# A change to a kernel

A Trainium2 kernel in raw Bass. Each change is traced through the code before it is run; then its result is given, and at the end why.

## The inputs

The reference program's inputs, by name, type and shape:

~~~text
x: float32 [4, 1024, 1024]
fside_BxSxS_0: float32 [4, 1024, 1024]
cond_512: float32 [4, 256]
L0_cond_w: float32 [1024]
L0_cond_u: float32 [1024]
L0_ffn_workspace: float32 [16, 1024]
L0_ffn_compete_w: float32 [16, 1024]
L0_ffn_compete_b: float32 [16]
L0_ffn_write_w: float32 [1024, 1024]
L0_ffn_write_b: float32 [1024]
L0_ffn_in_proj_w: float32 [3072, 1024]
L0_ffn_in_proj_b: float32 [3072]
L0_ffn_out_proj_w: float32 [1024, 1024]
L0_ffn_out_proj_b: float32 [1024]
L0_ffn_ig_w: float32 [1, 1024]
L0_ffn_ig_b: float32 [1]
L0_ffn_norm_pre_w: float32 [1024]
L0_ffn_norm_post_w: float32 [1024]
~~~

## The kernel

This version passes the check below. Parts that the changes do not touch are left out, as marked.

~~~python
import concourse.bass as bass
from concourse import mybir
from contextlib import ExitStack
fp32 = mybir.dt.float32
bf16 = mybir.dt.bfloat16
ALU = mybir.AluOpType
ACT = mybir.ActivationFunctionType
AXX = mybir.AxisListType.X
AXXY = mybir.AxisListType.XY
P = 128
B, T, C = 4, 1024, 1024
TD = 256
S, K = 16, 4
H = C // 64
NC = C // P
# ... lines 16 to 18 left out
HP = H // 2
Q = 4
TQ = T // Q
# ... lines 22 to 26 left out
def wait(eng, sem, count):
    if not (isinstance(count, int) and count <= 0):
        eng.wait_ge(sem, count)
# ... lines 30 to 40 left out
def build(nc, xT, kT, x, cond, w_cols, u_cols, work_t, cw_cols, npre_cols, npost_cols, cb_col, wr_T, wr_b, wq, wk_T,
          wv_T, bq_cols, bk_cols, bv_cols, wo_T, wo_b, npost, out):
    with ExitStack() as ctx:
        def sb(name, shape, dt=fp32):
            return ctx.enter_context(nc.sbuf_tensor(name, shape, dt))
        def sem(name):
            return ctx.enter_context(nc.semaphore(name))
# ... lines 48 to 50 left out
        xn_d = [nc.dram_tensor(f"x{t}_natural_scratch", [2 * B * T, C // 2], fp32).ap() for t in range(2)]
        rows_in = [sem(f"rows_in_{k}") for k in range(K)]
        xn_out = [[[sem(f"x{t}_natural_out_{pr}_{p}") for p in range(2)] for pr in range(2)] for t in range(2)]
        fold_ps, top_ok, idx_ok, sel_ok, e4_ok, w4_ok, xb_ok = (
            sem(v) for v in ("fold_ps", "top", "index", "sel", "e4", "w4", "Xb"))
# ... lines 56 to 78 left out
        def cut(at, n):
            return work[:, at:at + n]
# ... lines 81 to 88 left out
        weights = {"wr": (wr_T, [W0[:, 1024 * a:1024 * a + 1024] for a in range(8)]),
# ... lines 90 to 93 left out
        w_in = [[sem(f"weights_in_{i}_{a}") for a in range(8)] for i in range(3)]
        w_place = {"wr": 0, "wk": 1, "wv": 2, "wq": 0, "wo": 1}
        w_count = {"wr": (16, 48), "wk": (16, 48), "wv": (16, 32), "wq": (32, 64), "wo": (32, 64)}
        early = [(v, a) for v in ("wr", "wk", "wv") for a in range(8)]
        def send_weights(sp, v, a):
            sp.dma_start(weights[v][1][a], weights[v][0][:, a, :]).then_inc(w_in[w_place[v]][a], 16)
        def natural_stored(eng, t, m):
            if m >= 0:
                eng.wait_ge(xn_out[t][m // 16][m % 2], 16 * (m % 16 // 2 + 1))
        banks = [ctx.enter_context(nc.psum_tensor(f"bank{i}", [P, 2 * 512], fp32)) for i in range(4)]
# ... lines 104 to 107 left out
        cin = sem("const_in")
        c_id = sem("const_ident")
        c_dve = sem("const_dve")
        c_act = sem("const_act")
        hc_base, hc_dup, hc_in = (sem(f"head_const_{v}") for v in ("base", "dup", "in"))
# ... lines 113 to 123 left out
        def constants_sp(sp):
            sp.dma_start(kbuf[0], kT[0, :, :]).then_inc(k_in[0], 16)
            sp.dma_start(condb.rearrange("p (b d) -> p b d", b=B),
                         cond.rearrange("(o b) d -> o b d", o=1).broadcast_to([P, B, TD])).then_inc(cin, 16)
# ... lines 128 to 134 left out
        def constants_pool(pool):
# ... lines 136 to 141 left out
            for q in range(Q):
                nc.gpsimd.affine_select(out=fold[:], in_=fold[:], compare_op=ALU.not_equal, fill=1.0,
                                        base=-32 * q, pattern=[[0, 2], [-1, S]], channel_multiplier=1).then_inc(c_id, 1)
                pool.wait_ge(c_id, 5 + q)
        def constants_dve(dve):
# ... lines 147 to 166 left out
            half = small[:, 16:20].rearrange("p (b o) -> p b o", o=1).broadcast_to([P, B, NC])
# ... lines 168 to 174 left out
        def head_constants_dve(dve):
# ... lines 176 to 179 left out
            nc.vector.tensor_reduce(base[:, 0:1], quarters[:, :, S:32], AXXY, ALU.add).then_inc(hc_base, 1)
            dve.wait_ge(hc_base, B + 1)
            nc.vector.tensor_tensor(base[:, 0:1], base[:, 0:1], base[:, 1:2], ALU.add).then_inc(hc_dup, 1)
            for h in range(2):
                nc.vector.tensor_copy(dup[:, :, h, :], quarters[:, :, 0:S]).then_inc(hc_dup, 1)
            nc.vector.tensor_reduce(sumq[:, 0:32], ident[:].rearrange("p (q r) -> p r q", q=Q), AXX, ALU.add)\
                .then_inc(hc_base, 1)
            dve.wait_ge(hc_base, B + 2)
# ... lines 188 to 214 left out
        def stage_sem(held, name):
            if name not in held:
                held[name] = sem(name)
            return held[name]
        def fold_logits(pr, done):
            for q in range(Q):
                for b in (2 * pr, 2 * pr + 1):
                    last = nc.tensor.matmul(fold_to[pr][32 * b:32 * b + 32, q * TQ:(q + 1) * TQ], dup[:, q, :, :],
                                            lgacc[:, b, :], start=True, stop=True, skip_group_check=True)
            last.then_inc(done, 1)
# ... lines 225 to 230 left out
        def top_index(dve, t, pr, logit):
# ... lines 232 to 239 left out
            nc.vector.tensor_scalar(top8[h, 8:12], top8[h, 0:4], cbcol[h, :], None, ALU.add).then_inc(sel_ok, 1)
# ... lines 241 to 263 left out
        def sum_rows(dve, t, pr, k):
# ... lines 265 to 270 left out
            else:
                dve.wait_ge(xb_ok, 2 * K * t + K * pr + k)
                nc.vector.scalar_tensor_tensor(Xb[h, :], rowsG[k][h, :], top8[h, 8 + k:9 + k], Xb[h, :],
                                               ALU.mult, ALU.add).then_inc(xb_ok, 1)
        x0_out = sem("x0_out")
# ... lines 276 to 284 left out
        with nc.Block() as block:
            @block.sync
            def _(sp):
                def store_natural(n):
                    b, c = n // NC, n % NC
                    wait(sp, nat_ev, n + 1)
                    rows = xn_d[0].rearrange("(b u p h) c -> b h p u c", b=B, u=NC, h=2)
# ... lines 292 to 294 left out
                for n in range(NT):
# ... lines 296 to 300 left out
                    if n == 3:
                        sp.dma_start(npb, npost.rearrange("(o c) -> o c", o=1).broadcast_to([P, C])).then_inc(hc_in, 16)
# ... lines 303 to 322 left out
            def _(act):
                nc.scalar.preload_act_table_set("natural_log_exp_and_others")
                constants_act(act)
                for i in range(NT + 3):
# ... lines 327 to 335 left out
                    if 0 <= i - 3 < NT:
# ... lines 337 to 341 left out
                        nc.scalar.activation(nst[n % 2], ps_nat[:, :], ACT.Copy).then_inc(nat_ev, 1)
# ... lines 343 to 379 left out
            def _(dve):
                constants_dve(dve)
                def half(dst, src, d, done, x, y):
                    nc.vector.scalar_tensor_tensor(dst[:, x], src[:, y], d, src[:, x], ALU.mult, ALU.add)\
                        .then_inc(done, 1)
                def forward(v, d2, done):
                    nc.vector.tensor_tensor_scan(v[:, od], d2, v[:, od], 0.0, ALU.mult, ALU.add).then_inc(done, 1)
                def backward(v, d2, done):
                    back = v[:, ev][:, ::-1]
                    nc.vector.tensor_tensor_scan(back, d2, back, 0.0, ALU.mult, ALU.add).then_inc(done, 1)
# ... lines 390 to 446 left out
            def _(pool):
# ... lines 448 to 465 left out
                for i in range(1, NT + 2):
# ... lines 467 to 469 left out
                    if i > 1:
# ... lines 471 to 474 left out
                        nc.gpsimd.tensor_tensor(den[n % 2], den[n % 2], rbuf[n % 3], ALU.add).then_inc(s_ok, 1)
# ... lines 476 to 480 left out
            def _(pe):
                pe.wait_ge(c_id, 8)
                def add(ps, w, v, at, start):
                    n = v.shape[-1]
                    return nc.tensor.matmul(ps[:, at:at + n], w, v, start=start, stop=not start,
                                            skip_group_check=True)
                for n in range(NT + 1):
# ... lines 488 to 493 left out
                    if n > 0:
                        g = gfv[1 - p]
                        wait(pe, gfv_ok, 2 * n)
                        add(ps_num, ident[:], g[:, ev], 0, False)
                        add(ps_num, ident[:], g[:, od], HT, False)
                        add(ps_num, diag[1 - p], g[:, HT:T - 1], 1, False)
                        add(ps_num, diag[1 - p], g[:, 1:HT], HT, False).then_inc(num_ok, 1)
                    if n < NT:
# ... lines 502 to 504 left out
                        add(ps_den, ident[:], gfk[:, ev], 0, True)
                        add(ps_den, ident[:], gfk[:, od], HT, True)
                        add(ps_den, diag[p], gfk[:, HT:T - 1], 1, False)
                        add(ps_den, diag[p], gfk[:, 1:HT], HT, False).then_inc(sumk_ok, 1)
                    if n > 0:
                        wait(pe, x0_ok, n)
                        wait(pe, nat_ev, n - 1)
                        for tc in range(NC):
                            last = nc.tensor.transpose(ps_nat[:, tc * P:(tc + 1) * P], x0T[:, tc * P:(tc + 1) * P],
                                                       ident[:])
                        last.then_inc(nat_ok, 1)
                    if n < NT:
                        wait(pe, euv_ok, n + 1)
                        wait(pe, x0_ok, n)
                        add(ps_num, ident[:], euv[p][:, ev], 0, True)
                        add(ps_num, ident[:], euv[p][:, od], HT, True).then_inc(euv_used, 1)
                    if n > 0:
# ... lines 522 to 525 left out
                        for ps, w, v in ((ps_lg, cwz[:, c, :], x0T), (ps_ss, sumsq_w[:], den[1 - p])):
                            for q in range(Q):
                                last = nc.tensor.matmul(ps[32 * q:32 * q + 32, :], w, v[:, q * TQ:(q + 1) * TQ],
                                                        start=(c == 0 and ps is ps_lg), stop=(c == NC - 1),
                                                        skip_group_check=True)
                        last.then_inc(lg_ok, 1)
        CH = C // 2
        XbT, t1, tsum, natk, natv, wsT = (
            [cut(28672 + 512 * i + 256 * pr, 256) for pr in range(2)] for i in range(6))
# ... lines 535 to 545 stand in the diff
        obias = lgT
        xTb = [cut(36864 + 1024 * p, 1024).rearrange("p (c t) -> p c t", c=NC) for p in range(2)]
        xT_in = [sem("xT_in_even"), sem("xT_in_odd")]
        xr = [cut(45184 + 1024 * p, C) for p in range(2)]
        xr_in = [sem("xr_in_even"), sem("xr_in_odd")]
        xn_tiles = [v.rearrange("(m p h) c -> m p (h c)", m=NT, h=2) for v in xn_d]
# ... lines 552 to 559 left out
        def head(t):
            def hsem(name):
                return stage_sem(head_sems, f"head_{name}")
            c_in, st_s = hsem("constants_in"), hsem("bias_out")
            sc_ps = stage_sem(tail_sems, "tail_scores_ps")
            xbt_ps, xbt_ok, wr_ps, t1_ok, t2_ok = (hsem(x) for x in ("XbT_ps", "XbT", "write_ps", "t1", "t2"))
            ssq_ok, ln_ok, rs_ok, ws_ok, wst_ps = (hsem(x) for x in ("ssq", "ln", "rstd", "ws", "wsT_ps"))
# ... lines 567 to 573 stand in the diff
                eng.wait_ge(w_in[w_place[v]][a], w_count[v][t])
            def of_pair(v, pr):
                return v[:, 256 * pr:256 * pr + 256]
            def prod(i):
                return banks[(0, 3)[i % 2]]
# ... lines 579 to 589 stand in the diff
            with nc.Block() as block:
                @block.sync
                def _(sp):
                    for q in range(Q):
                        sp.dma_start(wbb[32 * q:32 * q + 32, :], wr_b[TQ * q:TQ * q + TQ]
                                     .rearrange("(o c) -> o c", o=1).broadcast_to([32, TQ])).then_inc(c_in, 16)
                    sp.wait_ge(ob_zero, 1)
                    sp.dma_start(obias[0:S, :], wo_b.rearrange("(o c) -> o c", o=1).broadcast_to([S, C])).then_inc(ob_in, 16)
                    for a in range(8):
                        sp.wait_ge(wr_ps, 8 + a + 1)
                        send_weights(sp, "wq", a)
                    for a in range(8):
                        sp.wait_ge(kk_ps, 8 + a + 1)
                        send_weights(sp, "wo", a)
                    sp.wait_ge(sb_ok, 1)
                    for g in range(2):
                        sp.dma_start(sb_d[:, 4 * g:4 * g + 4, :].rearrange("b j s -> j b s"),
                                     brows[::32, P * g:P * g + P].rearrange("j (b s) -> j b s", b=B))\
# ... lines 608 to 611 left out
                    sp.wait_ge(x0_out if t == 0 else x1T_out, 16 * NT)
                    sp.wait_ge(st_s, 32)
                    sp.dma_start(sbias.rearrange("p b x -> p (b x)"),
                                 sb_d.rearrange("(o b) h r -> o (b h r)", o=1).broadcast_to([P, B * HS]))\
                        .then_inc(bias_in, 16)
# ... lines 617 to 622 stand in the diff
                        pe.wait_ge(hc_dup, 3)
                        pe.wait_ge(hc_in, 16 * 9)
                        fold_logits(1, fold_ps)
                        keep_warm(6)
                    def columns_of_rows(pr):
# ... lines 628 to 630 left out
                        for j in range(4):
                            last = nc.tensor.transpose(psX[:, j * P:(j + 1) * P], Xb[:, j * P:(j + 1) * P], ident[:])
                        last.then_inc(xbt_ps, 1)
                        if pr == 0:
                            keep_warm(1)
                    def project(ps, xT, name, done, part):
                        for c in range(4 * part, 4 * part + 4):
                            wait_weights(pe, name, c)
                            for q in range(Q):
                                last = nc.tensor.matmul(
                                    ps[32 * q:32 * q + 32, :], xT[:, c, :], weights[name][1][c][:, TQ * q:TQ * q + TQ],
                                    start=(c == 0), stop=(c == NC - 1), skip_group_check=True)
                            last.then_inc(done, 1)
                    def unfold(ps, src, done):
                        for j in range(2):
                            last = nc.tensor.transpose(ps[:, j * P:(j + 1) * P], src[:, j * P:(j + 1) * P], ident[:])
                        last.then_inc(done, 1)
                    def unfold_values(pr):
                        pe.wait_ge(vn_ok, pr + 1)
                        pe.wait_ge(kk_ok, 4 * pr + 4)
                        unfold(psT[:, 256:512], natv[pr], vt_ps)
                    for pr in range(2):
# ... lines 653 to 663 left out
                        nc.tensor.matmul(psT[:, 0:1], sumq, hstat[:, 4 * pr:4 * pr + 1],
# ... lines 665 to 668 left out
                        for part in range(2):
                            project(of_pair(psV, pr), wsT[pr], "wv", vv_ps, part)
                            if part == 0:
                                pe.wait_ge(kn_ok, pr + 1)
                                pe.wait_ge(vv_ok, 4 * pr)
                                unfold(psT[:, 0:256], natk[pr], kt_ps)
                    pe.wait_ge(kk_ok, 8)
                    for hp in range(HP):
                        r0 = 32 * (hp % 4)
                        last = nc.tensor.matmul(psC[r0:r0 + 1, hp // 4 * P:(hp // 4 + 1) * P], bqc[:, hp:hp + 1],
                                                kkz[:, hp, :, :], start=True, stop=True, skip_group_check=True)
                    last.then_inc(sb_ps, 1)
                    unfold_values(1)
                    for hp in range(HP):
                        ps = prod(hp)
                        wait_product(pe, hp - 2)
                        wait_weights(pe, "wq", hp)
                        for c in range(NC):
                            last = nc.tensor.matmul(ps[:, c * P:(c + 1) * P],
                                                    weights["wq"][1][hp][:, c * P:(c + 1) * P], kkz[:, hp, :, :],
                                                    start=True, stop=True)
# ... lines 690 to 711 stand in the diff
                                                start=(c == 0), stop=(c == NC - 1))
                    last.then_inc(sc_ps, 1)
                def copy_product(eng, copy, i):
                    eng.wait_ge(prod_ps, i + 1)
                    copy(Amat[:, :, i, :].rearrange("p b (c r) -> p b c r", c=NC),
                         prod(i)[:, :].rearrange("p (c b r) -> p b c r", c=NC, b=B))\
                        .then_inc(ev_d if i % 2 else ev_a, 1)
                @block.gpsimd
                def _(pool):
                    for s in cond_sems if t == 0 else tail_sems.values():
                        pool.sem_clear(s)
# ... lines 723 to 729 stand in the diff
                def _(act):
                    nc.scalar.preload_act_table_set("natural_log_exp_and_others")
                    for pr in range(2):
                        act.wait_ge(xbt_ps, pr + 1)
                        for h in range(2):
                            nc.scalar.activation(
                                XbT[pr][:, 4 * h:4 * h + 4, :].rearrange("p j (b s) -> p j b s", b=2),
                                psX.rearrange("p (j b h s) -> p j b h s", j=4, b=B, h=2)[:, :, 2 * pr:2 * pr + 2, h, :],
                                ACT.Copy).then_inc(xbt_ok, 1)
# ... lines 739 to 744 left out
                        nc.scalar.activation(q[:, 1:2], psT[:, 0:1], ACT.Ln, bias=tiny[:, 2:3],
                                             scale=1.0 / C).then_inc(ln_ok, 1)
                        act.wait_ge(ln_ok, pr + 1)
                        nc.scalar.activation(q[:, 2:3], q[:, 1:2], ACT.Exp, scale=-0.5).then_inc(rs_ok, 1)
                        act.wait_ge(kk_ps, NC * (pr + 1))
                        act.wait_ge(rs_ok, pr + 1)
                        nc.scalar.activation(natk[pr], of_pair(psK, pr), ACT.Copy, scale=q[:, 2:3]).then_inc(kn_ok, 1)
                        act.wait_ge(vv_ps, NC * (pr + 1))
# ... lines 753 to 762 stand in the diff
                        top_weights(dve, 0, 0)
                        for k in range(K):
                            sum_rows(dve, 0, 0, k)
                        dve.wait_ge(fold_ps, 2)
                    logit = fold_to[1] if t == 0 else lgT
                    top_rows(dve, t, 1, logit)
                    top_index(dve, t, 1, logit)
                    dve.wait_ge(c_in, 16 * Q)
                    if t == 0:
                        dve.wait_ge(hc_in, 16 * 9)
                    for pr in range(2):
                        nc.vector.tensor_tensor(t1[pr], wbb, ws[:, 0 if t == 0 else pr, :], ALU.add).then_inc(t1_ok, 1)
                    top_weights(dve, t, 1)
                    def written(pr):
                        dve.wait_ge(wr_ps, NC * (pr + 1))
                        dve.wait_ge(t1_ok, pr + 1)
                        nc.vector.tensor_tensor(tsum[pr], of_pair(psW, pr), t1[pr], ALU.add).then_inc(t2_ok, 1)
                        dve.wait_ge(wst_ps, pr + 1)
                        nc.vector.tensor_tensor(wsT[pr].rearrange("p (q j) x -> p j q x", q=Q),
                                                psC[:, 0:256].rearrange("p (j q x) -> p j q x", j=2, q=Q),
                                                npostc[:].rearrange("p (q j o) -> p j q o", q=Q, o=1)
                                                .broadcast_to([P, 2, Q, 32]), ALU.mult).then_inc(wsT_ok, 1)
                        dve.wait_ge(rs_ok, pr + 1)
                        if pr == 0:
                            dve.wait_ge(t1_ok, 2)
                        nc.vector.scalar_tensor_tensor(ws[:, pr, :], tsum[pr], hstat[:, 4 * pr + 2:4 * pr + 3], npq,
                                                       ALU.mult, ALU.mult).then_inc(ws_ok, 1)
                    def spread(pr, at, z, bias, have, done):
                        dve.wait_ge(have, pr + 1)
# ... lines 792 to 801 stand in the diff
                    for k in range(K):
# ... lines 803 to 809 stand in the diff
                    spread(1, 0, kkz, bkc, kt_ps, kk_ok)
                    dve.wait_ge(sb_ps, 1)
                    nc.vector.tensor_copy(brows[:, 0:2 * P], psC[:, 0:2 * P]).then_inc(sb_ok, 1)
                    spread(1, 256, vvz, bvc, vt_ps, vv_ok)
# ... lines 814 to 824 stand in the diff
        att, attT = cut(42496, 256), cut(42752, 256)
        x1T, lp = cut(43008, C), cut(44032, P)
        lognat = [cut(44160 + P * i, P).rearrange("p (b h s) -> p b h s", b=B, h=2) for i in range(NC)]
        xo = [cut(43008, C), cut(44032, C)]
        junk = cut(47232, 512).bitcast(bf16)
        stat = sb("stat", [P, 8])
        mx, den16 = sb("mx", [P, H]), sb("den16", [P, H])
        def tail(t):
            first = t == 0
# ... lines 834 to 842 left out
            if first:
# ... lines 844 to 852 left out
            ps_s = [banks[0][:, 0:256], banks[0][:, 512:768]]
            ps_at, ps_l = banks[1][:, 0:256], banks[1][:, 512:640]
            ps_l2, ps_lt = banks[1][:, 640:672], banks[1][:, 768:768 + P]
            ps_o, ps_x = banks[2], banks[3]
            rcp, mxp = (den16[:], mx[:]) if first else (banks[3][:, 512:528], banks[3][:, 528:544])
# ... lines 858 to 863 left out
            def tiles(eng, body, lag):
                if first:
                    for n in range(NT + lag):
                        body(n, n % 2)
                else:
                    over_tiles(eng, body, lag)
            with nc.Block() as block:
                @block.sync
                def _(sp):
                    def store(m, p):
                        if first:
# ... lines 875 to 878 left out
                        elif isinstance(m, int) and m == NT - 2:
                            sp.wait_ge(last_fin, 1)
                            sp.dma_start(out[m, :, :], x1s[p]).then_inc(x1_out[p], 16)
                        elif isinstance(m, int) and m == NT - 1:
                            for h in range(2):
                                half = slice(CH * h, CH * h + CH)
                                sp.wait_ge(last_fin, h + 2)
                                sp.dma_start(out[m, :, half], x1s[p][:, half]).then_inc(x1_out[p], 16)
# ... lines 887 to 889 left out
                    def load_residual(m, p):
                        if not (isinstance(m, int) and m < 2):
                            wait(sp, y_ok, m - 1)
                            load_rows(sp, t, m, p)
                        if not first:
                            wait(sp, fin, m - 1)
                            sp.dma_start(xo[p], x[m, :, :]).then_inc(xo_in[p], 16)
                    def step(b, tc, m, p):
                        if not (isinstance(m, int) and m < 2):
                            wait(sp, sc_ps, m - 1)
                            load_x(sp, t, b, tc, m, p)
                        if exists(m - 4):
# ... lines 902 to 908 stand in the diff
                            for tc in range(NC):
                                step(b, tc, b * NC + tc, tc % 2)
                        else:
                            with sp.Fori(0, NC // 2) as j:
                                for p in range(2):
# ... lines 914 to 918 left out
                    if not first:
# ... lines 920 to 922 left out
                def _(pe):
                    def scores(m, p, part):
# ... lines 925 to 928 left out
                        for c in range(4 * part, 4 * part + 4):
                            last = nc.tensor.matmul(ps_s[p], xTb[p][:, c, :], Amat[:, i, :, c * 32:c * 32 + 32],
                                                    start=(c == 0), stop=(c == NC - 1))
                        if part == 1:
                            last.then_inc(sc_ps, 1)
                    def body(m, p):
                        if exists(m + 1):
                            scores(m + 1, 1 - p, 0)
                        if exists(m):
                            wait(pe, att_ok, m + 1)
                            wait(pe, at_ev, m)
                            for k in range(2):
                                last = nc.tensor.transpose(ps_at[:, k * P:(k + 1) * P], att[:, k * P:(k + 1) * P],
                                                           ident[:])
                            last.then_inc(at_ps, 1)
                        if first and turns(m):
# ... lines 945 to 949 left out
                            if m == NT:
                                wait(pe, bias_ok, NT)
                                for _ in range(2):
                                    nc.tensor.matmul(banks[0][:, 0:512], ident[:], Amat[:, B - 1, 0:2, :],
                                                     start=True, stop=True)
                        if exists(m + 1):
                            scores(m + 1, 1 - p, 1)
                        if exists(m):
# ... lines 958 to 963 stand in the diff
                                    for k in range(2):
                                        last = nc.tensor.matmul(ps_o[:, cols], attT[:, k * P:(k + 1) * P],
                                                                Bmat[k][:, i, cols], start=(k == 0), stop=(k == 1),
                                                                skip_group_check=True)
                                    last.then_inc(last_o, 1)
                            else:
                                for k in range(2):
                                    for h in range(2):
                                        cols = slice(512 * h, 512 * h + 512)
                                        last = nc.tensor.matmul(ps_o[:, cols], attT[:, k * P:(k + 1) * P],
                                                                Bmat[k][:, i, cols], start=(k == 0), stop=(k == 1),
                                                                skip_group_check=True)
                                last.then_inc(o_ps, 1)
                        if first and exists(m - 2):
# ... lines 978 to 980 left out
                            for c in range(NC):
                                q = c % Q
                                last = nc.tensor.matmul(ps_l[32 * q:32 * q + 32, :], cwz[:, c, :],
                                                        (x1T if m - 2 < NT - 1 else y)[:, c * P:(c + 1) * P],
                                                        start=(c < Q), stop=(c >= Q),
                                                        skip_group_check=True)
                            last.then_inc(l_ps, 1)
                        if first and exists(m - 1):
                            wait(pe, x1_ok, m)
                            for c in range(NC):
                                last = nc.tensor.transpose(ps_x[:, c * P:(c + 1) * P],
                                                           x1s[1 - p][:, c * P:(c + 1) * P], ident[:])
                            last.then_inc(xt_ps, 1)
                        if first and exists(m - 2):
                            wait(pe, lp_ok, m - 1)
                            nc.tensor.matmul(ps_l2, lp, fold[:].rearrange("p h s -> p (h s)"), start=True, stop=True).then_inc(l2_ps, 1)
                    tiles(pe, body, 3 if first else 0)
                @block.vector
                def _(dve):
                    def submax(m, p):
                        s3 = sc[p].rearrange("p (h s) -> p h s", h=H)
                        wait(dve, sc_ps, m + 1)
                        wait(dve, bias_in, 16 * (t + 1))
                        nc.vector.tensor_tensor(sc[p], ps_s[p], sbias[:, m // NC, :], ALU.add)\
# ... lines 1005 to 1008 left out
                        nc.vector.tensor_tensor(s3, s3,
                                                mxp.rearrange("p (h o) -> p h o", o=1).broadcast_to([P, H, S]),
                                                ALU.subtract).then_inc(sub_ok, 1)
                    def logits_natural(m, p):
                        if first and exists(m - 3):
# ... lines 1014 to 1020 left out
                    def residual(m, p):
                        if exists(m - 1):
# ... lines 1023 to 1026 left out
                            nc.vector.tensor_tensor(y, ps_o[:, :], xr[1 - p], ALU.add).then_inc(y_ok, 1)
                    def body(m, p):
                        if exists(m):
                            e3 = sc[p].rearrange("p (h s) -> p h s", h=H)
                            wait(dve, e_ok, m + 1)
                            nc.vector.tensor_reduce(den16[:], e3, AXX, ALU.add).then_inc(sum_ok, 1)
# ... lines 1033 to 1036 left out
                            nc.vector.tensor_tensor(att.rearrange("p (h s) -> p h s", h=H), e3,
                                                    rcp.rearrange("p (h o) -> p h o", o=1)
                                                    .broadcast_to([P, H, S]), ALU.mult).then_inc(att_ok, 1)
                        if first and m == NT:
# ... lines 1041 to 1047 left out
                        if exists(m - 1):
                            if not first and isinstance(m, int) and m == NT - 1:
# ... lines 1050 to 1077 left out
                    def last_rows(z):
                        wait(dve, xr_in[1], NT * 16)
                        for h in range(2):
                            half = slice(CH * h, CH * h + CH)
# ... lines 1082 to 1095 left out
                        for h in range(2):
                            half = slice(CH * h, CH * h + CH)
                            nc.vector.scalar_tensor_tensor(z[:, half], z[:, half], stat[:, 2:3], xo[1][:, half],
                                                           ALU.mult, ALU.add).then_inc(last_fin, 1)
# ... lines 1100 to 1104 left out
                def _(act):
# ... lines 1106 to 1109 left out
                    def att_rows(m):
                        wait(act, at_ps, m + 1)
                        wait(act, o_ps, m)
                        nc.scalar.activation(attT, ps_at, ACT.Copy).then_inc(at_ev, 1)
                    def logit_columns(m):
# ... lines 1115 to 1117 left out
                        nc.scalar.activation(lgT[h, tc * P:(tc + 1) * P], ps_lt[h, :], ACT.Copy).then_inc(lt_ev, 1)
                    def norm(m):
# ... lines 1120 to 1122 left out
                        nc.scalar.activation(stat[:, 1:2], stat[:, 0:1], ACT.Ln, bias=tiny[:, 2:3],
                                             scale=1.0 / C).then_inc(ln_ok, 1)
                        wait(act, ln_ok, m + 1)
                        nc.scalar.activation(stat[:, 2:3], stat[:, 1:2], ACT.Exp, scale=-0.5).then_inc(rs_ok, 1)
                    def logit_parts(m):
                        wait(act, l_ps, m + 1)
                        nc.scalar.activation(lp, ps_l, ACT.Copy).then_inc(lp_ok, 1)
# ... lines 1130 to 1133 left out
                    def next_norm(m, p):
                        q = stat2[p]
                        wait(act, ssq2_ok, m + 1)
                        nc.scalar.activation(q[:, 1:2], q[:, 0:1], ACT.Ln, bias=tiny[:, 2:3],
                                             scale=1.0 / C).then_inc(ln2_ok, 1)
                        wait(act, ln2_ok, m + 1)
                        nc.scalar.activation(q[:, 2:3], q[:, 1:2], ACT.Exp, scale=-0.5).then_inc(rs2_ok, 1)
                    def columns(m):
# ... lines 1142 to 1145 left out
                        nc.scalar.activation(x1T if m < NT - 1 else y, ps_x[:, :], ACT.Copy).then_inc(xt_ev, 1)
# ... lines 1147 to 1176 left out
                    if not first:
                        for h in range(2):
                            half = slice(CH * h, CH * h + CH)
# ... lines 1180 to 1182 left out
                            if h == 0:
                                act.wait_ge(last_sq, 1)
                                nc.scalar.activation(stat[:, 4:5], stat[:, 0:1], ACT.Identity, bias=tiny[:, 2:3],
                                                     scale=1.0 / C).then_inc(last_eps, 1)
                        act.wait_ge(last_sq, 2)
                        act.wait_ge(last_eps, 1)
                        nc.scalar.activation(stat[:, 3:4], stat[:, 1:2], ACT.Ln, bias=stat[:, 4:5],
                                             scale=1.0 / C).then_inc(ln_ok, 1)
                        wait(act, ln_ok, NT)
                        nc.scalar.activation(stat[:, 2:3], stat[:, 3:4], ACT.Exp, scale=-0.5).then_inc(rs_ok, 1)
                if first:
                    @block.gpsimd
                    def _(pool):
                        for s in head_sems.values():
                            pool.sem_clear(s)
                        nc.gpsimd.memset(cut(44160, NC * P), 0.0).then_inc(zero_ok, 1)
                        gather_rows(pool, 1, 0)
                else:
                    @block.gpsimd
                    def _(pool):
                        def body(m, p):
# ... lines 1204 to 1207 left out
                            nc.gpsimd.tensor_tensor(x1s[p], x1s[p], xo[p], ALU.add).then_inc(fin, 1)
# ... lines 1209 to 1215 left out
def kernel(**inputs):
# ... lines 1217 to 1220 left out
    def cols(v, rep=1):
# ... lines 1222 to 1261 left out
~~~

## The check

Each version is built for the chip and then run in the instruction-level simulator with its race detector on. The run must end, and the outputs must be finite and agree with the reference within bounds. A version can fail by a data race, a semaphore race, a deadlock, NaN or inf, wrong values, a read of memory that it has not written, or a refusal by the build. The simulator fills memory that was never written with NaN and refuses most reads of bytes that still belong to an earlier tile.

## Change 1, to the kernel above

~~~diff
--- before.py
+++ after.py
@@ -535,11 +535,21 @@
         XbT, wsT = ([v.rearrange("p (c x) -> p c x", c=NC) for v in z] for z in (XbT, wsT))
         wbb = cut(28672 + 3072, 256)
         kkz = cut(40960, 1024).rearrange("p (h b s) -> p h b s", h=HP, b=B)
-        vvz = cut(44160, 1024).rearrange("p (h b s) -> p h b s", h=HP, b=B)
+        vvz = cut(44160, 512).rearrange("p (h r b s) -> p h r b s", h=HP, r=2, b=2)
         brows = cut(36864, CH)
         Amat = AM.rearrange("p (b h x) -> p b h x", b=B, h=HP)
         Bmat = [BM[:, 4096 * k:4096 * k + 4096].rearrange("p (b x) -> p b x", b=B) for k in range(2)]
-        groups = [(k, b) for b in range(B) for k in range(2)]
+        groups = [(k, r) for r in range(2) for k in range(2)]
+        Bodd = [cut(1024 * g, C) for g in range(4)]
+        brows_in = [[sem(f"B_rows_in_{r}_{e}") for e in range(2)] for r in range(2)]
+        def send_rows(sp, t, g, e):
+            k, r = groups[g]
+            sp.wait_ge(grp_odd[k], 2 * t + r + 1)
+            sp.wait_ge((grp_first if e else grp_second)[k], 2 * t + r + 1)
+            for j in range(4):
+                rows = slice(32 * j + S * e, 32 * j + S * e + S)
+                sp.dma_start(Bmat[k][rows, 2 * r + 1 - e, :], Bodd[g][rows, :]).then_inc(brows_in[r][e], 16)
+        grp_odd, grp_first, grp_second = ([sem(f"B_{v}_{k}") for k in range(2)] for v in ("odd", "first", "second"))
         sbias = sb("sbias", [P, B, HS])
         bias_in = sem("score_bias_in")
         x1T_out = sem("x1T_out")
@@ -567,7 +577,7 @@
             wsT_ok, kk_ps, kz, kk_ok, vv_ps, vv_ok = (hsem(x) for x in ("wsT", "kk_ps", "kkz0", "kk", "vv_ps", "vv"))
             ss_ps, kn_ok, vn_ok, kt_ps, vt_ps = (hsem(x) for x in ("ssq_ps", "kk_nat", "vv_nat", "kkT_ps", "vvT_ps"))
             prod_ps, ev_a, ev_d, sb_ps, sb_ok = (hsem(x) for x in ("prod_ps", "ev_act", "ev_dve", "sb_ps", "sb"))
-            grp_ps, grp_d, grp_a, ob_zero, ob_in = (hsem(x) for x in ("B_ps", "B_dve", "B_act", "bias_zero", "bias_in"))
+            grp_ps, ob_zero, ob_in = (hsem(x) for x in ("B_ps", "bias_zero", "bias_in"))
             psW, psK, psV = banks[0][:, 0:512], banks[0][:, 512:1024], banks[1][:, 0:512]
             psX, psC, psT = banks[1][:, 512:1024], banks[2][:, 0:512], banks[2][:, 512:1024]
             def wait_weights(eng, v, a):
@@ -579,11 +589,8 @@
             def wait_product(eng, i):
                 if i >= 0:
                     eng.wait_ge(ev_d if i % 2 else ev_a, i // 2 + 1)
-            def group_bank(g):
-                return banks[1 + g % 3]
-            def wait_group(eng, g):
-                if g >= 0:
-                    eng.wait_ge(grp_a if g % 2 else grp_d, g // 2 + 1)
+            def group_bank(g, e):
+                return banks[(1, 2, 3, 0)[2 * (g % 2) + e]]
             def keep_warm(n):
                 for _ in range(n):
                     nc.tensor.matmul(psT, ident[:], npb[:, 0:512], start=True, stop=True)
@@ -617,6 +624,8 @@
                     for m in range(2):
                         load_x(sp, t, 0, m, m, m)
                         load_rows(sp, t, m, m)
+                    for g in range(2):
+                        send_rows(sp, t, g, 1)
                 @block.tensor
                 def _(pe):
                     if t == 0:
@@ -690,22 +699,27 @@
                         last.then_inc(prod_ps, 1)
                     pe.wait_ge(vv_ok, 8)
                     pe.wait_ge(sb_ok, 1)
-                    for g, (k, b) in enumerate(groups):
+                    for g, (k, r) in enumerate(groups):
                         if g < 2:
                             for j in range(4):
                                 wait_weights(pe, "wo", 4 * k + j)
-                        if g == 2:
+                        if g == 1:
+                            wait_product(pe, HP - 2)
                             wait_product(pe, HP - 1)
-                        wait_group(pe, g - 3)
-                        for h in range(2):
-                            cols = slice(CH * h, CH * h + CH)
+                        if g > 1:
+                            pe.wait_ge(grp_odd[k], 2 * t + r)
+                            pe.wait_ge(grp_first[k], 2 * t + r)
+                            pe.wait_ge(grp_second[k], 2 * t + r)
+                        for half in range(2):
+                            cols = slice(CH * half, CH * half + CH)
                             for j in range(4):
-                                last = nc.tensor.matmul(group_bank(g)[32 * j:32 * j + 32, cols],
-                                                        vvz[:, 4 * k + j, b, :], weights["wo"][1][4 * k + j][:, cols],
-                                                        start=True, stop=True, skip_group_check=True)
-                        last.then_inc(grp_ps, 1)
-                    wait_product(pe, HP - 2)
-                    wait_product(pe, HP - 1)
+                                for e in range(2):
+                                    rows = slice(64 * e, 64 * e + 64)
+                                    last = nc.tensor.matmul(group_bank(g, e)[32 * j:32 * j + 32, cols],
+                                                            vvz[rows, 4 * k + j, r, :, :], weights["wo"][1][4 * k + j][rows, cols],
+                                                            start=True, stop=True, skip_group_check=True)
+                            last.then_inc(grp_ps, 1)
+                    pe.wait_ge(grp_odd[1], 2 * t + 2)
                     pe.wait_ge(xT_in[0], 16 + 256 * t)
                     for c in range(NC):
                         last = nc.tensor.matmul(banks[0][:, 0:HS], xTb[0][:, c, :], Amat[:, 0, :, c * 32:c * 32 + 32],
@@ -723,7 +737,6 @@
                     if t == 1:
                         pool.wait_ge(x1T_out, 16 * NT)
                     nc.gpsimd.memset(kkz.rearrange("p h b s -> p (h b s)"), 0.0).then_inc(kz, 1)
-                    nc.gpsimd.memset(vvz.rearrange("p h b s -> p (h b s)"), 0.0).then_inc(kz, 1)
                     gather_rows(pool, t, 1)
                     nc.gpsimd.memset(obias[:], 0.0).then_inc(ob_zero, 1)
                 @block.scalar
@@ -753,10 +766,15 @@
                         nc.scalar.activation(natv[pr], of_pair(psV, pr), ACT.Copy, scale=q[:, 2:3]).then_inc(vn_ok, 1)
                     for i in range(0, HP, 2):
                         copy_product(act, lambda o, x: nc.scalar.activation(o, x, ACT.Copy), i)
-                    for g in range(1, 8, 2):
-                        k, b = groups[g]
-                        act.wait_ge(grp_ps, g + 1)
-                        nc.scalar.activation(Bmat[k][:, b, :], group_bank(g)[:, :], ACT.Copy).then_inc(grp_a, 1)
+                    for g, (k, r) in enumerate(groups):
+                        act.wait_ge(grp_ps, 2 * g + 2)
+                        if k == 0:
+                            act.wait_ge(grp_first[k], 2 * t + r + 1)
+                            nc.scalar.activation(Bmat[k][:, 2 * r + 1, :], group_bank(g, 0)[:, :], ACT.Copy).then_inc(grp_second[k], 1)
+                        else:
+                            nc.scalar.activation(Bodd[g], group_bank(g, 1)[:, :], ACT.Copy).then_inc(grp_odd[k], 1)
+                            act.wait_ge(grp_second[k], 2 * t + r + 1)
+                            nc.scalar.activation(Bmat[k][:, 2 * r, :], group_bank(g, 0)[:, :], ACT.Copy).then_inc(grp_first[k], 1)
                 @block.vector
                 def _(dve):
                     if t == 0:
@@ -792,10 +810,17 @@
                         for j in range(2):
                             for e in range(2):
                                 rows = slice(64 * e, 64 * e + 64)
+                                have_s = psT[rows, at + P * j:at + P * j + P]\
+                                    .rearrange("p (q b s) -> p q b s", q=Q, b=2)
+                                if z is kkz:
+                                    to = z[rows].rearrange("p (q j) (r b) (e s) -> p j q r (b e) s", j=2, r=2, e=2)\
+                                        [:, j, :, pr, slice(0, 4, 3) if e == 0 else slice(1, 3), :]
+                                else:
+                                    to = z[rows].rearrange("p (q j) r b s -> p j q r b s", j=2)[:, j, :, pr, :, :]
+                                    if e == 1:
+                                        have_s = have_s[:, :, ::-1, :]
                                 nc.vector.tensor_tensor(
-                                    z[rows].rearrange("p (q j) b s -> p j q b s", j=2)
-                                    [:, j, :, 2 * pr:2 * pr + 2, S * e:S * e + S],
-                                    psT[rows, at + P * j:at + P * j + P].rearrange("p (q b s) -> p q b s", q=Q, b=2),
+                                    to, have_s,
                                     bias[rows, :].rearrange("p (q j o i) -> p j q o i", j=2, o=1, i=1)[:, j, :, :, :]
                                     .broadcast_to([64, Q, 2, S]), ALU.add).then_inc(done, 1)
                     written(0)
@@ -803,7 +828,7 @@
                         if k == 0:
                             dve.wait_ge(xbt_ps, 1)
                         sum_rows(dve, t, 1, k)
-                    dve.wait_ge(kz, 2)
+                    dve.wait_ge(kz, 1)
                     spread(0, 0, kkz, bkc, kt_ps, kk_ok)
                     spread(0, 256, vvz, bvc, vt_ps, vv_ok)
                     written(1)
@@ -814,11 +839,13 @@
                     for i in range(1, HP, 2):
                         copy_product(dve, nc.vector.tensor_copy, i)
                     dve.wait_ge(ob_in, 16)
-                    for g in range(0, 8, 2):
-                        k, b = groups[g]
-                        dve.wait_ge(grp_ps, g + 1)
-                        nc.vector.tensor_tensor(Bmat[k][:, b, :], group_bank(g)[:, :], obias[:], ALU.add)\
-                            .then_inc(grp_d, 1)
+                    for g, (k, r) in enumerate(groups):
+                        dve.wait_ge(grp_ps, 2 * g + 2)
+                        if k == 0:
+                            nc.vector.tensor_tensor(Bmat[k][:, 2 * r, :], group_bank(g, 0)[:, :], obias[:], ALU.add).then_inc(grp_first[k], 1)
+                            nc.vector.tensor_tensor(Bodd[g], group_bank(g, 1)[:, :], obias[:], ALU.add).then_inc(grp_odd[k], 1)
+                        else:
+                            nc.vector.tensor_copy(Bmat[k][:, 2 * r + 1, :], group_bank(g, 0)[:, :]).then_inc(grp_second[k], 1)
         x1s = [cut(38912 + 1024 * i, 1024) for i in (0, 1)]
         y = cut(40960, C)
         sc = [cut(41984 + 256 * i, 256) for i in (0, 1)]
@@ -902,7 +929,16 @@
                             store(m - 4, p)
                         if exists(m - 2):
                             load_residual(m - 2, p)
-                        if first and 4 <= m < 28:
+                        if isinstance(m, int) and m < 3:
+                            for k in range(2):
+                                send_rows(sp, t, (0, 2, 2)[m] + k, (0, 1, 0)[m])
+                        if first and m == 8:
+                            for r in range(2):
+                                for e in range(2):
+                                    sp.wait_ge(brows_in[r][e], 8 * 16)
+                        if first and 8 <= m < 28:
+                            send_weights(sp, *early[m - 8])
+                        if first and 24 <= m < 28:
                             send_weights(sp, *early[m - 4])
                     for b in range(B):
                         if b == 0 or first:
@@ -958,6 +994,12 @@
                             i = m // NC
                             wait(pe, at_ev, m + 1)
                             wait(pe, y_ok, m)
+                            if isinstance(m, int) and m == 0:
+                                pe.wait_ge(brows_in[0][1], 128 * t + 128)
+                            if isinstance(m, int) and m == 3:
+                                pe.wait_ge(brows_in[0][0], 128 * t + 128)
+                                for e in range(2):
+                                    pe.wait_ge(brows_in[1][e], 128 * t + 128)
                             if not first and isinstance(m, int) and m == NT - 1:
                                 for h in range(2):
                                     cols = slice(512 * h, 512 * h + 512)
~~~

### Trace

1. The hunks in order.
 - Setup: `vvz` shrinks to 512 columns (h=8, r=2, b=2, s=16). `groups` becomes (k, r). New are `Bodd` at work columns 0..4095, `brows_in` (4 semaphores), `send_rows` and `grp_odd/first/second` (6).
 - Head names: `grp_d`, `grp_a` and `wait_group` go; `group_bank(g, e)` picks from banks (1,2,3,0).
 - Head SP: two `send_rows(.., 1)` calls.
 - Head PE: 64-row matmuls, new waits, new final wait.
 - Pool: the `vvz` memset goes.
 - ACT and DVE: new evacuations. `spread` has new orders, and `kz` is awaited at 1.
 - Tail SP: six more send calls, and `early` is delayed. Tail PE: waits at m = 0 and m = 3.

2. Is every byte of `vvz` written without the memset? The destination is `z[rows]...[:, j, :, pr, :, :]`, shape [64, 4, 2, 16]. Over j, e and pr it covers 2·4·2·2·16 = 512 columns on both partition halves. PE waits `vv_ok` ≥ 8 (four per pair) before the groups. Nothing is left unwritten. The region is shared with tail 0's `lognat`, whose uses lie in an earlier Block, so that order is likely kept.

3. Do shapes match in `spread`? For kkz, `(b e)` merges strides 32 and 16 into step 16, count 4. `slice(0,4,3)` gives slots 0 and 3, `slice(1,3)` gives 1 and 2: two each, matching `have_s` [64,4,2,16]. Thus even batches hold (head 0, head 1) and odd batches (head 1, head 0). The other half of each slot stays zero from the kkz memset. Legal PSUM-plus-SBUF operands.

4. Does B follow the swapped order? For e=0, output partition 32j+16b+s is batch 2r+b, head 0. For e=1 `[:, :, ::-1, :]` makes rows 0..15 batch 2r+1 and rows 16..31 batch 2r, head 1. `send_rows` with e=1 moves rows 16..31 into batch 2r: (head 0, head 1). With e=0 it moves rows 0..15 into batch 2r+1: (head 1, head 0). This equals the kkz order. `brows`, hence `sbias`, comes from kkz and swaps too; maxima and sums group by 16 and do not care.

5. Is the output bias still added once? `obias` is nonzero on rows 0..15 only. For k=0 it goes into batch 2r (rows kept) and into `Bodd`, whose rows 0..15 go to batch 2r+1. The plain copy's rows 0..15 there are overwritten. Once per batch; values agree.

6. PSUM row tiles. e=0 reads partitions 0..63 and e=1 reads 64..127, different row tiles. The Trainium skill's PSUM page says different row tiles must not hit one bank at once. For g=0, e=0 goes to banks[1] and e=1 to banks[2]; for g=1, banks[3] and banks[0]. Each half is a separate 2 KiB bank and the four j take separate quadrants. No collision between the two. Starts 64 and 32j fit the tensor-engine page's positions.

7. Bank reuse. g=0 takes banks 1 and 2 after `vv_ok` 8 and `sb_ok` 1, so psV, psT and psC are read out. g=1 takes 3 and 0 after `wait_product` for products 6 and 7 (`ev_a` 4, `ev_d` 4). g=2 (k=0, r=1) waits all three at 2t+1; g=3 the same for k=1. The last matmul into banks[0] waits `grp_odd[1]` ≥ 2t+2, the reader of `group_bank(3,1)` = banks[0]. Closed.

8. ACT against DVE on one bank. k=0: DVE reads bank e=0, incs `grp_first`, then reads e=1; ACT waits `grp_first` before reading e=0. k=1: DVE reads e=0 for `grp_second`; ACT reads e=1, then waits `grp_second`, then reads e=0. Never the same bank together.

9. Counts. `grp_ps` rises inside the half loop, 2 per group, 8 in all; waits are 2, 4, 6, 8. Each persistent `grp_*` rises 2 per t, to 4. `send_rows` e=1 waits `grp_first`, the writer of batch 2r for either k; e=0 waits `grp_second`, the writer of 2r+1. `brows_in[r][e]` gets 4 DMAs × 2 k × 16 = 128 per t. Waits are 128 at SP and 128t+128 at PE: full totals, so the DMA page's warning about partial counts of shared semaphores is met.

10. Could a cycle form? DVE's first output waits only `grp_ps` 2; ACT then runs; PE goes on at g=2. SP's sends need only these. Tail PE m=3 needs SP steps 0..2; step 2 waits `sc_ps` ≥ 1, given by the head's first score. No cycle.

11. `Bodd` over other data. Lines 81 to 88, which place `W0`, are left out; `wr` and `wq` live in `W0`. The added m == 8 wait before `early` fits `Bodd` lying in `W0`. Writers of `Bodd` wait `grp_ps` ≥ 2, after every wq matmul of PE, whose matmuls complete in program order. For t=0, `wr` is loaded only after all four `brows_in` reach 128. `early` indices: m 8..27 gives 0..19 and m 24..27 gives 20..23, so all 24 chunks are sent.

12. Is Bmat read before its rows arrive? Batch 0 is used at m 0..7; PE waits `brows_in[0][1]` at m=0. Batch 1 starts at m=8 and the rest is awaited at m=3. For t=0 m is an int. For t=1 the test needs `over_tiles` to pass 3 as an int; its lines are left out. SP's own loop unrolls b = 0 statically, as `b == 0 or first` shows. Nothing printed contradicts the same for PE.

13. Weighing: no printed line shows a fault. The riskiest new access is PE's read of `Bmat` batches 1 to 3 after the row DMAs, closed by the m == 3 waits on `brows_in`. The forecast is a pass, with the unseen `over_tiles` and `W0` placement as the remaining doubt.

Verdict before the run: it passes the check (chance of passing: 77 in 100).

### Result

The version passed the check. It also gave the right result on a Trainium2 chip.

## Why change 1 passed

A near version failed with a semaphore race:

~~~text
SemaphoreRace: SP (I-3743) waits for semaphore $189 B_odd >= 1, which can be met by DVE (I-4442) (incremented it to 1) and also by Activation (I-4332) (incremented it to 2): on hardware the wait may pass after either.
~~~

From that version to this one:

~~~diff
--- before.py
+++ after.py
@@ -545,10 +545,10 @@
         def send_rows(sp, t, g, e):
             k, r = groups[g]
-            sp.wait_ge(grp_odd, 4 * t + g + 1)
-            sp.wait_ge(grp_first if e else grp_second, 4 * t + g + 1)
+            sp.wait_ge(grp_odd[k], 2 * t + r + 1)
+            sp.wait_ge((grp_first if e else grp_second)[k], 2 * t + r + 1)
             for j in range(4):
                 rows = slice(32 * j + S * e, 32 * j + S * e + S)
                 sp.dma_start(Bmat[k][rows, 2 * r + 1 - e, :], Bodd[g][rows, :]).then_inc(brows_in[r][e], 16)
-        grp_odd, grp_first, grp_second = (sem(f"B_{v}") for v in ("odd", "first", "second"))
+        grp_odd, grp_first, grp_second = ([sem(f"B_{v}_{k}") for k in range(2)] for v in ("odd", "first", "second"))
         sbias = sb("sbias", [P, B, HS])
         bias_in = sem("score_bias_in")
@@ -708,7 +708,7 @@
                             wait_product(pe, HP - 1)
                         if g > 1:
-                            pe.wait_ge(grp_odd, 4 * t + g - 1)
-                            pe.wait_ge(grp_first, 4 * t + g - 1)
-                            pe.wait_ge(grp_second, 4 * t + g - 1)
+                            pe.wait_ge(grp_odd[k], 2 * t + r)
+                            pe.wait_ge(grp_first[k], 2 * t + r)
+                            pe.wait_ge(grp_second[k], 2 * t + r)
                         for half in range(2):
                             cols = slice(CH * half, CH * half + CH)
@@ -720,5 +720,5 @@
                                                             start=True, stop=True, skip_group_check=True)
                             last.then_inc(grp_ps, 1)
-                    pe.wait_ge(grp_odd, 4 * t + 4)
+                    pe.wait_ge(grp_odd[1], 2 * t + 2)
                     pe.wait_ge(xT_in[0], 16 + 256 * t)
                     for c in range(NC):
@@ -770,10 +770,10 @@
                         act.wait_ge(grp_ps, 2 * g + 2)
                         if k == 0:
-                            act.wait_ge(grp_first, 4 * t + g + 1)
-                            nc.scalar.activation(Bmat[k][:, 2 * r + 1, :], group_bank(g, 0)[:, :], ACT.Copy).then_inc(grp_second, 1)
+                            act.wait_ge(grp_first[k], 2 * t + r + 1)
+                            nc.scalar.activation(Bmat[k][:, 2 * r + 1, :], group_bank(g, 0)[:, :], ACT.Copy).then_inc(grp_second[k], 1)
                         else:
-                            nc.scalar.activation(Bodd[g], group_bank(g, 1)[:, :], ACT.Copy).then_inc(grp_odd, 1)
-                            act.wait_ge(grp_second, 4 * t + g + 1)
-                            nc.scalar.activation(Bmat[k][:, 2 * r, :], group_bank(g, 0)[:, :], ACT.Copy).then_inc(grp_first, 1)
+                            nc.scalar.activation(Bodd[g], group_bank(g, 1)[:, :], ACT.Copy).then_inc(grp_odd[k], 1)
+                            act.wait_ge(grp_second[k], 2 * t + r + 1)
+                            nc.scalar.activation(Bmat[k][:, 2 * r, :], group_bank(g, 0)[:, :], ACT.Copy).then_inc(grp_first[k], 1)
                 @block.vector
                 def _(dve):
@@ -843,8 +843,8 @@
                         dve.wait_ge(grp_ps, 2 * g + 2)
                         if k == 0:
-                            nc.vector.tensor_tensor(Bmat[k][:, 2 * r, :], group_bank(g, 0)[:, :], obias[:], ALU.add).then_inc(grp_first, 1)
-                            nc.vector.tensor_tensor(Bodd[g], group_bank(g, 1)[:, :], obias[:], ALU.add).then_inc(grp_odd, 1)
+                            nc.vector.tensor_tensor(Bmat[k][:, 2 * r, :], group_bank(g, 0)[:, :], obias[:], ALU.add).then_inc(grp_first[k], 1)
+                            nc.vector.tensor_tensor(Bodd[g], group_bank(g, 1)[:, :], obias[:], ALU.add).then_inc(grp_odd[k], 1)
                         else:
-                            nc.vector.tensor_copy(Bmat[k][:, 2 * r + 1, :], group_bank(g, 0)[:, :]).then_inc(grp_second, 1)
+                            nc.vector.tensor_copy(Bmat[k][:, 2 * r + 1, :], group_bank(g, 0)[:, :]).then_inc(grp_second[k], 1)
         x1s = [cut(38912 + 1024 * i, 1024) for i in (0, 1)]
         y = cut(40960, C)
~~~

The place most easily broken is the signalling of `Bodd` and the two `Bmat` writes. For k=0 DVE writes `Bodd[g]` and ACT writes batch 2r+1; for k=1 ACT writes `Bodd[g]` and DVE writes batch 2r+1. So the engine that increments each of odd, first and second changes with k.

In the near version both k share one semaphore: `sp.wait_ge(grp_odd, 4 * t + g + 1)`. The DVE increment for g=0 and the ACT increment for g=1 have no order between them: before its increment DVE waits on `grp_ps`, and ACT waits on `grp_ps` and, for g=0, on `grp_first`, which DVE raises before it writes `Bodd[0]`. The message says so: SP's `B_odd >= 1` can be met by DVE or by Activation. If ACT came first, SP could send `Bodd[0]` before DVE had written it.

Here the semaphores are lists indexed by k. `grp_odd[0]` is incremented by DVE alone, `grp_odd[1]` by ACT alone; `grp_first` and `grp_second` likewise have one engine per k. Each gets one increment per r, so `2 * t + r + 1` names exactly one producer instruction. The deciding rule, that a wait's count must not be reachable with an increment that the wait does not count and that is ordered neither after the wait nor after the increments it counts, fits the message.

The trace in hindsight. Step 9 came nearest: it recounted `grp_*` to two per t and 4 in all, and the waits fit. But it never asked which engine makes each increment, so the single producer per k, the deciding fact, went unstated. Step 8 orders ACT against DVE within one k, not across k. The counts in step 9 are right. Step 10's "waits only `grp_ps` 2" leaves out `dve.wait_ge(ob_in, 16)` before the loop; that wait was there before the change and closes no cycle. Steps 11 and 12 rested on left-out lines (`W0` placement, `over_tiles`); the simulator pass settles those doubts for the simulator, and the chip run gave the right result.

To carry over. When evacuations alternate between two engines, list for each semaphore which engine makes each increment; a shared count that some of the engines' unordered increments can meet without the others names no producer, while one semaphore per producer does.
